# A change to a kernel

A Trainium2 kernel in raw Bass. Each change is traced through the code before it is run; then its result is given, and at the end why.

## The inputs

The reference program's inputs, by name, type and shape:

~~~text
L0_attn_hidden_states: float32 [16, 256, 128]
L0_attn_Wq: float32 [128, 128]
L0_attn_bq: float32 [128]
L0_attn_Wk: float32 [128, 128]
L0_attn_bk: float32 [128]
L0_attn_Wv: float32 [128, 128]
L0_attn_bv: float32 [128]
L0_attn_W1: float32 [128, 128]
L0_attn_b1: float32 [128]
L0_attn_W2: float32 [128, 16]
L0_attn_b2: float32 [16]
L0_ffn_router_w: float32 [32, 128]
L0_ffn_router_bias: float32 [32]
L0_ffn_gate_w: float32 [32, 128, 128]
L0_ffn_up_w: float32 [32, 128, 128]
L0_ffn_down_w: float32 [32, 128, 128]
L0_ffn_sgate_w: float32 [512, 128]
L0_ffn_sup_w: float32 [512, 128]
L0_ffn_sdown_w: float32 [128, 512]
L1_attn_ln1_g: float32 [128]
L1_attn_ln1_b: float32 [128]
L1_attn_ln2_g: float32 [128]
L1_attn_ln2_b: float32 [128]
L1_attn_time_decay: float32 [128]
L1_attn_time_first: float32 [128]
L1_attn_time_mix_k: float32 [128]
L1_attn_time_mix_v: float32 [128]
L1_attn_time_mix_r: float32 [128]
L1_attn_att_Wk: float32 [128, 128]
L1_attn_att_Wv: float32 [128, 128]
L1_attn_att_Wr: float32 [128, 128]
L1_attn_att_Wo: float32 [128, 128]
L1_attn_cm_k: float32 [128]
L1_attn_cm_r: float32 [128]
L1_attn_ffn_Wk: float32 [512, 128]
L1_attn_ffn_Wr: float32 [128, 128]
L1_attn_ffn_Wv: float32 [128, 512]
L1_ffn_shared_w1: float32 [512, 128]
L1_ffn_shared_w2: float32 [128, 512]
L1_ffn_experts_w1: float32 [8, 512, 128]
L1_ffn_experts_w2: float32 [8, 128, 512]
L1_ffn_gate_w: float32 [8, 128]
~~~

## The kernel

This version passes the check below. Parts that the changes do not touch are left out, as marked.

~~~python
import itertools
from contextlib import ExitStack
import numpy as np
import concourse.bass as bass
from concourse import mybir
F32 = mybir.dt.float32
F32R = mybir.dt.float32r
BF16 = mybir.dt.bfloat16
I32 = mybir.dt.int32
ALU = mybir.AluOpType
ACT = mybir.ActivationFunctionType
AX = mybir.AxisListType
P = 128
NB, T = 16, 256
TILES = NB * T // P
GROUPS = 8
TPG = TILES // GROUPS
GW = TPG * P
BPG = GW // T
TPB = T // P
N = TILES * P
HEADS, HD = 16, 8
HR = 32
LO, HI = 16, 16
VC = 2 * HD + 2
# ... lines 26 to 31 left out
CH_RWKV = 4
# ... lines 33 to 38 left out
FROM = 1
# ... lines 40 to 64 left out
class Chain:
    def __init__(self, eng, sem, base=0):
        self.eng, self.sem, self.base, self.n = eng, sem, base, 0
    def mark(self, ins):
        self.n += 1
        ins.then_inc(self.sem, 1)
    def wait(self):
        self.eng.wait_ge(self.sem, FROM + self.base + self.n)
    def link(self, ins):
        self.mark(ins)
        self.wait()
def build(nc, a, out):
    top = ExitStack()
    with top:
# ... lines 79 to 81 left out
        def ready_semaphores(n):
            engines = (nc.sync, nc.scalar, nc.vector, nc.gpsimd, nc.tensor)
            for i in range(n):
                ready.append(nc.alloc_semaphore(f"ready_{next(serial)}"))
                engines[i % len(engines)].sem_inc(ready[-1], FROM)
# ... lines 87 to 96 left out
        def renew_semaphores(pool):
            for x in spent:
                pool.sem_clear(x)
            for x in spent:
                pool.sem_inc(x, FROM)
# ... lines 102 to 105 left out
        h_tok = keep("h_tok", N)
        ident = keep("ident", P)
# ... lines 108 to 113 left out
        g_stats, g_mv = keep("g_stats", TPG * 6), keep("g_mv", TPG * 2)
# ... lines 115 to 131 left out
        def merge_steps(c, st, mean_, var_, tmp_, count):
# ... lines 133 to 136 left out
            c.wait()
# ... lines 138 to 141 left out
            c.wait()
            c.mark(nc.vector.tensor_scalar(tmp_, tmp_, count / 2, None, ALU.mult))
            yield
            c.wait()
            c.mark(nc.vector.tensor_tensor(var_, var_, tmp_, ALU.add))
            yield
            c.wait()
        def inverse_root_steps(c, y, v, tmp):
            c.mark(nc.vector.tensor_scalar(y.bitcast(I32), v.bitcast(I32), -0.5, ROOT_SEED, ALU.mult, ALU.add))
            yield
            for _ in range(ROOT_STEPS):
                c.wait()
                c.mark(nc.vector.tensor_tensor(tmp, y, y, ALU.mult))
                yield
                c.wait()
                c.mark(nc.vector.scalar_tensor_tensor(tmp, tmp, -0.5, v, ALU.mult, ALU.mult))
                yield
                c.wait()
                c.mark(nc.vector.scalar_tensor_tensor(y, tmp, 1.5, y, ALU.add, ALU.mult))
                yield
            c.wait()
# ... lines 163 to 169 left out
        def group_root_steps(c, st, mv, rstd_, var_, tmp):
# ... lines 171 to 173 left out
            c.wait()
# ... lines 175 to 177 left out
            c.wait()
            yield from inverse_root_steps(c, rstd_[:, :], var_[:, :], tmp)
        def group_stats(c, src, st):
            for t in range(TPG):
                c.mark(nc.vector.bn_stats(st[:, t * 6:t * 6 + 6], src[:, t * P:(t + 1) * P]))
        def group_root(c, src, st, mv, rstd_, var_):
            group_stats(c, src, st)
            c.wait()
# ... lines 186 to 196 left out
        with ExitStack() as s:
            x_loaded = [semaphore("x_loaded") for _ in range(XPARTS)]
            made = semaphore("constants_made")
            with nc.Block() as block:
# ... lines 201 to 212 left out
                def _(pool):
                    nc.gpsimd.memset(ident[:, :], 0.0).then_inc(made, 1)
# ... lines 215 to 219 left out
        with ExitStack() as c_weights:
            c_in = {n: c_weights.enter_context(nc.sbuf_tensor("c_" + n, [P, a[n].shape[1]], F32)) for n in RWKV_IN}
# ... lines 222 to 226 left out
def attention0(nc, a, env):
    x_tok, y_tok, h_tok = env["x_tok"], env["y_tok"], env["h_tok"]
    ident, ones = env["ident"], env["ones"]
    phase = ExitStack()
    with phase:
# ... lines 232 to 243 left out
        with ExitStack() as s:
            def tb(name, cols, dt=F32, rows=P):
                return s.enter_context(nc.sbuf_tensor(name, [rows, cols], dt))
# ... lines 247 to 277 left out
            with nc.Block() as block:
                @block.sync
                def _(sp):
# ... lines 281 to 284 left out
                    for i, n in enumerate("qk"):
                        sp.dma_start(w_qk[:, i * P:(i + 1) * P], a["W" + n]).then_inc(weights, 16)
# ... lines 287 to 305 left out
                def _(pe):
# ... lines 307 to 309 left out
                    for half in range(2):
# ... lines 311 to 322 left out
                        if not half:
                            env["transposes"](pe, h_tok, ps[6:8], rows_ready, fm_ps, fm_sb, range(GPH, GROUPS))
                        pe.wait_ge(qk_sb, FROM + (half + 1) * NQ)
                        for i in range(NTURN):
# ... lines 327 to 329 left out
                            for t in range(TPG):
                                o = (i * TPG + t) * P
                                last = nc.tensor.transpose(ps[2 + n % 2][:, t * P:(t + 1) * P],
                                                           qk_tok[:, o:o + P], ident[:, :])
                            last.then_inc(turned_ps, 1)
                    pe.wait_ge(turned_sb, FROM + 2 * NTURN)
                    def step(g, u):
# ... lines 337 to 350 left out
                        if not is_at(g, GROUPS):
                            pe.wait_ge(centred, FROM + g + 1)
                            pe.wait_ge(vt_sb, FROM + g)
                            for t in range(TPG):
                                last = nc.tensor.transpose(ps[7][:, t * P:(t + 1) * P],
                                                           v_cent[:, t * P:(t + 1) * P], ident[:, :])
# ... lines 357 to 359 left out
                def _(act):
                    for rows, first in ((slice(0, HR), 0), (slice(HR, PR), HR), (slice(PR, P), 0)):
                        nc.scalar.activation(pick[rows, :].rearrange("p (h t) -> p h t", t=P),
                                             ident[rows, first:first + HEADS].unsqueeze(2).broadcast_to(
                                                 [rows.stop - rows.start, HEADS, P]), ACT.Copy).then_inc(pick_made, 1)
                    nc.scalar.activation(q_parts[PR:P, :].rearrange("p (t c) -> p t c", c=P),
                                         env["zeros"][PR:P, :].unsqueeze(1).broadcast_to([P - PR, TILES, P]),
                                         ACT.Copy).then_inc(rows_cleared, 1)
                    with act.Fori(0, GROUPS // 2) as g2:
                        for u in range(2):
                            act.wait_ge(fm_ps, FROM + g2 * 2 + u + 1)
                            nc.scalar.activation(at(h_fm, g2 * (2 * GW) + u * GW, GW), ps[6 + u][:, :],
                                                 ACT.Copy).then_inc(fm_sb, 1)
                    for n in range(2 * NTURN):
# ... lines 374 to 376 left out
                        nc.scalar.activation(
                            dst[:, hq * TPG:(hq + 1) * TPG, half * NB // 2:(half + 1) * NB // 2, :],
                            ps[2 + n % 2][:, :].rearrange("p (h b t) -> p h b t", h=TPG, t=HI),
                            ACT.Copy).then_inc(turned_sb, 1)
                    act.wait_ge(weights, FROM + WLOADS * 16)
                    for g in range(GROUPS):
# ... lines 383 to 393 left out
                        nc.scalar.activation(v_tok[:, g * GW:(g + 1) * GW], ps[7][:, :], ACT.Copy).then_inc(vt_sb, 1)
                @block.vector
                def _(dve):
# ... lines 397 to 405 left out
                    def row_roots(half):
# ... lines 407 to 412 left out
                        c.wait()
                        yield from env["inverse_root_steps"](c, rstd[:, cols], spread[:, cols], env["root_tmp"][:, 0:HT])
                    def normed(g):
                        for t in range(g * TPG, (g + 1) * TPG):
                            last = nc.vector.tensor_scalar(h_tok[:, t * P:(t + 1) * P], x_tok[:, t * P:(t + 1) * P],
# ... lines 418 to 452 left out
                    def centre(g):
# ... lines 454 to 457 left out
                        c.wait()
# ... lines 459 to 467 left out
                        c.wait()
                        dve.sem_inc(centred, 1)
# ... lines 470 to 487 left out
        with ExitStack() as s:
            def tb(name, cols, dt=F32, rows=P):
                return s.enter_context(nc.sbuf_tensor(name, [rows, cols], dt))
            sem = lambda n: env["semaphore"](n)
            psq = [s.enter_context(nc.psum_tensor(f"ps_q{i}", [P, HQ * T], F32)) for i in range(2)]
            pso = [s.enter_context(nc.psum_tensor(f"ps_o{i}", [P, GW], F32)) for i in range(2 * TPB)]
# ... lines 494 to 499 left out
            rest = tb("rest", HEADS * VC)
# ... lines 501 to 523 left out
            with nc.Block() as block:
                @block.vector
                def _(dve):
# ... lines 527 to 542 left out
                    def constant_parts():
# ... lines 544 to 549 left out
                        c.wait()
# ... lines 551 to 590 left out
                    def step(b_, parity):
                        now, before = not is_at(b_, NB), not is_at(b_, 0)
                        if now:
# ... lines 594 to 596 left out
                        if now:
# ... lines 598 to 605 left out
                def _(act):
                    act.sem_inc(qk_sb, AHEAD)
                    with act.Fori(0, NB // AHEAD) as b4_:
                        for u in range(AHEAD):
                            b_ = b4_ * AHEAD + u
                            act.wait_ge(qk_rows, FROM + b4_ * AHEAD + u + 1)
                            nc.scalar.activation(q_parts[0:HR, bass.ds(b_ * T, T)], qn[u][0:HR, :], ACT.Copy)
                            act.wait_ge(parted, FROM + b4_ * AHEAD + u + 1)
                            nc.scalar.activation(hi_r[u][HR:PR, :], qn[u][HR:PR, :], ACT.Copy).then_inc(high_out, 1)
                            act.wait_ge(qk_ps, FROM + AHEAD + b4_ * AHEAD + u + 1)
                            for x, dst in enumerate((q_tok, k_tok)):
                                last = nc.scalar.activation(
                                    at(dst, b_ * (TPB * HEADS), TPB * HEADS).rearrange("p (u h) -> p u h", h=HEADS),
                                    pso[u][:, x * TPB * P:(x + 1) * TPB * P].rearrange(
                                        "p (u h) -> p u h", h=P)[:, :, 0:HEADS], ACT.Copy)
                            last.then_inc(qk_sb, 1)
                    act.wait_ge(ksum_ps, FROM + 1)
                    nc.scalar.activation(k_sum[:, :], pso[1][:, 0:NB * HEADS], ACT.Copy, scale=0.5).then_inc(ksum_sb, 1)
                    with act.Fori(0, NB // 2) as b2_:
                        for u in range(2):
                            nc.scalar.activation(k_neg[u][:, :], at(k_tok, b2_ * (2 * TPB * HEADS) + u * TPB * HEADS,
                                                                    TPB * HEADS),
                                                 ACT.Copy, scale=-1.0).then_inc(neg_ready, 1)
                            for j in range(TPB):
# ... lines 630 to 641 left out
                                nc.scalar.activation(part[:, :, 0, :], cols[:, :].rearrange(
                                    "p (h r) -> p h r", r=VC), ACT.Copy).then_inc(hi_ready, 1)
# ... lines 644 to 648 left out
                                nc.scalar.activation(part[:, :, 1, :], rest[:, :].rearrange(
                                    "p (h r) -> p h r", r=VC), ACT.Copy).then_inc(mid_ready, 1)
                                signs(1).then_inc(masks_act, 1)
                @block.gpsimd
                def _(pool):
# ... lines 654 to 656 left out
                    pool.sem_inc(parted, AHEAD)
# ... lines 658 to 669 left out
                    r3 = rest[:, :].rearrange("p (h r) -> p h r", r=VC)
# ... lines 671 to 694 left out
                    def step(b_, parity):
                        now, before = not is_at(b_, NB), not is_at(b_, 0)
                        if now:
# ... lines 698 to 707 left out
                        if now:
# ... lines 709 to 711 left out
                def _(pe):
                    pe.sem_inc(qk_ps, AHEAD)
                    pe.wait_ge(rows_cleared, 1 + 2 * AHEAD)
                    with pe.Fori(0, NB // AHEAD) as b4_:
                        for u in range(AHEAD):
                            pe.wait_ge(qk_rows, FROM + b4_ * AHEAD + u + 1)
                            pe.wait_ge(qk_sb, FROM + b4_ * AHEAD + u + 1)
                            for x, src in enumerate((qn[u], kn[u])):
                                for t in range(TPB):
                                    o = (x * TPB + t) * P
                                    last = nc.tensor.transpose(pso[u][:, o:o + P], src[:, t * P:(t + 1) * P],
                                                               ident[:, :])
# ... lines 724 to 770 left out
                    def step(b_, parity):
                        now, before = not is_at(b_, NB), not is_at(b_, 0)
                        if now:
# ... lines 774 to 777 left out
                        if now:
# ... lines 779 to 782 left out
                        if now:
# ... lines 784 to 788 left out
def routed(nc, a, env, layer):
    x_tok, y_tok, h_tok, ident = (env[n] for n in ("x_tok", "y_tok", "h_tok", "ident"))
# ... lines 791 to 817 left out
    with ExitStack() as s:
        def tb(name, cols, dt=F32, rows=P):
            return s.enter_context(nc.sbuf_tensor(pre + name, [rows, cols], dt))
        def bank(name, n=1):
# ... lines 822 to 910 left out
        def tile(x, t):
            return x[:, t * P:(t + 1) * P]
        def group(x, g):
            return x[:, g * GW:(g + 1) * GW]
        with nc.Block() as block:
            @block.sync
            def _(sp):
# ... lines 918 to 951 left out
                if not gated:
                    for g in range(GROUPS):
                        sp.wait_ge(x_ready, FROM + g + 1)
                        sp.dma_start(env["out"][g * BPG:(g + 1) * BPG].rearrange("b (u p) c -> p b u c", p=P),
                                     group(x_tok, g).rearrange("p (b u c) -> p b u c", u=TPB, c=P)).then_inc(
# ... lines 957 to 963 left out
            def _(pool):
# ... lines 965 to 984 left out
                for part in range(NP):
                    pool.wait_ge(placed, FROM + part + 1)
                    for t in range(part * PT, (part + 1) * PT):
                        for k in range(K):
                            nc.gpsimd.indirect_dma_start(
                                out=xs[part], out_offset=bass.IndirectOffsetOnAxis(ap=rows_of[:, t * K + k:t * K + k + 1], axis=0),
                                in_=tile(h_tok, t), in_offset=None, bounds_check=ROWS - 1).then_inc(scattered[t // TPG], 16)
# ... lines 992 to 1006 left out
            def _(pe):
                def turn(g):
# ... lines 1009 to 1011 left out
                    for t in range(TPG):
                        last = nc.tensor.transpose(ps_t[:, t * P:(t + 1) * P], tile(h_tok, g * TPG + t), ident[:, :])
# ... lines 1014 to 1035 left out
                def owners(part):
                    pe.wait_ge(owner_ready, FROM + part + 1)
                    nc.tensor.matmul(ps_l[0:1, 0:P], owner[:, :], ident[:, :], start=True, stop=True).then_inc(owner_ps, 1)
# ... lines 1039 to 1109 left out
                def turn_x(q):
# ... lines 1111 to 1115 left out
                    for t in range(TPG):
                        o = slice(t * P, (t + 1) * P)
                        last = nc.tensor.transpose(bank_x(q)[:, o], x_rows[q % XB][:, o], ident[:, :])
# ... lines 1119 to 1129 left out
                def turn_h(n):
                    pe.wait_ge(t_hidden, FROM + n + 1)
                    pe.wait_ge(y_sb, FROM + max(n + TURN_H - 1 - DOWN, 0))
                    for t in range(TPG):
                        o = slice(t * P, (t + 1) * P)
                        last = nc.tensor.transpose(bank_h(n)[:, o], hidden[n % HB][:, o], ident[:, :])
# ... lines 1136 to 1161 left out
                def turn_wide(n):
                    pe.wait_ge(t_hidden, FROM + n + 1)
                    pe.wait_ge(h_sb, FROM + max(n - 1, 0))
                    for i in range(CH1):
                        o = slice(i * P, (i + 1) * P)
                        last = nc.tensor.transpose(bank_h(n)[:, o], hidden[n % HB][:, o], ident[:, :])
# ... lines 1168 to 1210 left out
            def _(act):
# ... lines 1212 to 1217 left out
                def norm_x(g):
                    if g // 2 >= SCALED:
                        act.wait_ge(x_scaled, FROM + g // 2 + 1 - SCALED)
                    for t in range(g * TPG, (g + 1) * TPG):
                        last = nc.scalar.activation(tile(h_tok, t), tile(x_tok, t), ACT.Identity,
                                                    bias=shift_x[:, t:t + 1], scale=rstd[:, t:t + 1])
                    last.then_inc(h_ready, 1)
                def turned(g):
                    act.wait_ge(fm_ps, FROM + g + 1)
                    nc.scalar.activation(h_fm[g][:, :], ps_t[:, :], ACT.Copy).then_inc(fm_sb, 1)
                def high(g):
                    act.wait_ge(fm_sb, FROM + g + 1)
                    nc.scalar.activation(h_hi[g][:, :], h_fm[g][:, :], ACT.Copy).then_inc(hi_sb, 1)
# ... lines 1231 to 1290 left out
                def x_out(q):
                    act.wait_ge(x_ps, FROM + q + 1)
                    act.wait_ge(first_ps, FROM + max(q - 1, 0) * (1 if gated else TPG))
                    nc.scalar.activation((x_turned if gated else x_hi)[q % 2][:, :], bank_x(q)[:, :],
                                         ACT.Copy).then_inc(x_sb, 1)
# ... lines 1296 to 1305 left out
                def h_out(n):
                    act.wait_ge(h_ps, FROM + n + 1)
                    act.wait_ge(y_ps, FROM + max(n - TB + 1, 0))
                    nc.scalar.activation(h_turned[n % TB][:, :], bank_h(n)[:, :],
                                         ACT.Copy).then_inc(h_sb, 1)
                def y_out(q):
# ... lines 1312 to 1314 left out
                    nc.scalar.activation(y_rows[q % YB][:, :], bank_y(q)[:, :], ACT.Copy).then_inc(y_sb, 1)
# ... lines 1316 to 1337 left out
            def _(dve):
                c = Chain(dve, dve_own)
                cs, cr = Chain(dve, stats_own), Chain(dve, root_own)
                def add_x(g):
                    dve.wait_ge(y_normed, FROM + g + 1 - ADDED)
                    nc.vector.tensor_tensor(group(x_tok, g), group(x_tok, g), group(y_tok, g), ALU.add).then_inc(x_added, 1)
# ... lines 1344 to 1348 left out
                def x_scales(pair):
                    t0, t1 = 2 * pair * TPG, 2 * (pair + 1) * TPG
                    own_var, own_tmp = rstd[:, t0:t1], spread[:, t0:t1]
                    cs.wait()
# ... lines 1353 to 1355 left out
                    cr.wait()
# ... lines 1357 to 1385 left out
                def choose(part):
# ... lines 1387 to 1394 left out
                    c.wait()
# ... lines 1396 to 1402 left out
                    c.wait()
                    c.link(nc.vector.tensor_tensor(M, L[:, :, 0:E], R[:, :, 0:E], ALU.not_equal))
                    dve.sem_inc(mask_ready, 1)
# ... lines 1406 to 1413 left out
                def bases(part):
# ... lines 1415 to 1424 left out
                    dve.sem_inc(summed, 1)
                def place(part):
# ... lines 1427 to 1434 left out
                    c.wait()
                    c.link(nc.vector.tensor_scalar(rows_of[:, t0 * K:t1 * K].rearrange("p (t k) -> p t k", k=K),
                                                   P8[:, t0:t1, 0:K], -1.0, None, ALU.add))
                    dve.sem_inc(placed, 1)
                    c.link(nc.vector.tensor_reduce(owner[:, :], below[:, :], axis=AX.X, op=ALU.add))
                    c.link(nc.vector.tensor_scalar(owner[:, :], owner[:, :], float(E - 1), float(WE), ALU.min, ALU.mult))
                    dve.sem_inc(owner_ready, 1)
                def table(part):
# ... lines 1443 to 1447 left out
                    dve.sem_inc(table_read, 1)
# ... lines 1449 to 1463 left out
                def shared_out(g):
                    dve.wait_ge(sum_ps, FROM + (g + 1) * SH)
                    nc.vector.tensor_copy(group(y_tok, g), ps_sum[g % len(ps_sum)][:, :]).then_inc(sum_out, 1)
# ... lines 1467 to 1472 left out
                dve.sem_inc(y_scaled, 1)
# ... lines 1474 to 1556 left out
                cn, residuals = Chain(dve, normed), []
                def residual(g):
                    y = group(y_tok, g)
                    dve.wait_ge(combined, FROM + (g + 1) * TPG)
                    g_stats, g_mv, g_rstd = env["g_stats"], env["g_mv"], env["g_rstd"]
                    env["group_stats"](cn, y, g_stats)
                    yield
                    cn.wait()
                    yield from env["group_root_steps"](cn, g_stats, g_mv, g_rstd, env["g_var"], env["root_tmp"][:, 0:TPG])
                    for t in range(TPG):
                        cols = slice(t * P, (t + 1) * P)
                        cn.mark(nc.vector.tensor_scalar(y[:, cols], y[:, cols], g_mv[:, 2 * t:2 * t + 1], g_rstd[:, t:t + 1],
# ... lines 1569 to 1571 left out
                    cn.wait()
                    nc.vector.tensor_tensor(group(x_tok, g), group(x_tok, g), y, ALU.add).then_inc(x_ready, 1)
# ... lines 1574 to 1628 left out
def rwkv(nc, a, env):
    x_tok, y_tok, h_tok, ident = env["x_tok"], env["y_tok"], env["h_tok"], env["ident"]
    stats, mean, spread, root_tmp = (env[n] for n in ("stats", "mean", "spread", "root_tmp"))
    g_stats, g_mv, g_rstd, g_var = (env[n] for n in ("g_stats", "g_mv", "g_rstd", "g_var"))
    W1T = T + 1
    KINDS = 4
    names = ("k", "v", "r")
    with ExitStack() as s:
        def tb(name, cols, dt=F32, rows=P):
            return s.enter_context(nc.sbuf_tensor("c_" + name, [rows, cols], dt))
# ... lines 1639 to 1645 left out
        vec = env["c_in"]
        mats = {**vec, **{n: tb(n, CH_RWKV * P) for n in ("ffn_Wk", "ffn_Wv")}}
        rest_of = {n: tb(n + "_rest", 1) for n in ("time_mix_k", "time_mix_v", "time_mix_r", "cm_k", "cm_r")}
        now_W, was_W = ({n: tb(f"{x}_W{n}", P) for n in names} for x in ("now", "was"))
        decay, w_row = tb("decay", 1), tb("w_row", T)
        roots, root_of = tb("roots", 2 * TILES), tb("root_of", 2 * TILES)
        rstd, scale1 = roots[:, 0:TILES], roots[:, TILES:2 * TILES]
# ... lines 1653 to 1660 stand in the diff
        ex = pair("ex", KINDS * GW)
        wkv = pair("wkv", GW)
        a_st, b_st, num, den = tb("a_st", BPG * W1T), tb("b_st", BPG * W1T), tb("num", GW), tb("den", GW)
        kk = [tb(f"kk{i}", GW) for i in range(CH_RWKV)]
        gate, prod = tb("gate", GW), tb("prod", GW)
        ps_t = [bank(f"t{i}") for i in range(2)]
        ps_kvr = [bank(f"kvr{i}") for i in range(2)]
        ps_f = [bank(f"f{i}") for i in range(2)]
        ps_o, ps_v = bank("o"), bank("v")
        GPP, PT, GB = GROUPS // 2, TILES // 2, 2 * TPG
        rows_of0, weight0 = env["rows_of0"], env["weight0"]
        got = [tb(f"got{i}", K0 * P) for i in range(GB)]
        t_stats = tb("t_stats", TPG * 6)
        t_mv, t_rstd, t_var, t_shift = tb("t_mv", TPG * 2), tb("t_rstd", TPG), tb("t_var", TPG), tb("t_shift", TPG)
        t_tmp = tb("t_tmp", TPG)
# ... lines 1676 to 1682 stand in the diff
        gaps_made, widened, exped, wkv_ready, o_ps, o_sb = map(
            sem, ("gaps_made", "widened", "exped", "wkv_ready", "o_ps", "o_sb"))
        scaled2, rows2, fm2_ps, xc_ready, f_mixed = map(
            sem, ("scaled2", "rows2", "fm2_ps", "xc_ready", "f_mixed"))
        f_ps, f_sb, squared, v_ps, prod_ready, y_out, stats_done = map(
            sem, ("f_ps", "f_sb", "squared", "v_ps", "prod_ready", "y_out", "stats_done"))
# ... lines 1689 to 1693 left out
        FJ = CH_RWKV + 1
        def group(x, g):
            return x[:, g * GW:(g + 1) * GW]
        def tile(x, g, t):
            return x[:, (g * TPG + t) * P:(g * TPG + t + 1) * P]
        def col(x, g, t):
            return x[:, g * TPG + t:g * TPG + t + 1]
        with nc.Block() as block:
            @block.sync
            def _(sp):
                for n in ("ffn_Wk", "ffn_Wv"):
                    sp.dma_start(mats[n][:, :], a[n]).then_inc(loaded, 16)
                sp.wait_ge(loaded, FROM + 32)
            @block.vector
            def _(dve):
                c0 = Chain(dve, chain0)
                for x in (xa, xc):
                    for u in range(2):
                        c0.mark(nc.vector.memset(b3(x[u][:, :], W1T)[:, :, 0:1], 0.0))
                nc.vector.memset(b3(peak[:, :], W1T)[:, :, 0:1], NEVER)
                nc.vector.memset(b3(a_st[:, :], W1T)[:, :, 0:1], 0.0)
                nc.vector.memset(b3(b_st[:, :], W1T)[:, :, 0:1], 0.0)
                c0.mark(nc.vector.memset(w_row[:, :], 0.0))
                def row_scales(t0, t1):
                    cols = slice(t0, t1)
                    var = spread[:, cols]
                    env["merge_stats"](c0, stats[:, t0 * 6:t1 * 6], mean[:, cols], var, root_tmp[:, 0:t1 - t0], P // 2)
# ... lines 1721 to 1723 left out
                    c0.mark(nc.vector.tensor_scalar(of[:, 0], var, 1.0 / P, LN_EPS, ALU.mult, ALU.add))
                    c0.link(nc.vector.tensor_scalar(of[:, 1], var, (1.0 + LN_EPS) / P, LN_EPS * LN_EPS, ALU.mult, ALU.add))
                    yield
                    yield from env["inverse_root_steps"](c0, y, of, tmp)
                    c0.mark(nc.vector.scalar_tensor_tensor(shift0[:, cols], mean[:, cols], -1.0, rstd[:, cols], ALU.mult,
                                                           ALU.mult))
                    c0.link(nc.vector.scalar_tensor_tensor(shift1[:, cols], mean[:, cols], -1.0, scale1[:, cols], ALU.mult,
                                                           ALU.mult))
                    dve.sem_inc(scaled1, 1)
                for _ in row_scales(0, TILES // 2):
                    pass
                for n in rest_of:
                    c0.mark(nc.vector.tensor_scalar(rest_of[n][:, :], vec[n][:, :], -1.0, 1.0, ALU.mult, ALU.add))
                c0.wait()
                dve.sem_inc(rests_made, 1)
                for n in names:
                    W = mats["att_W" + n][:, :]
                    c0.mark(nc.vector.tensor_scalar(now_W[n][:, :], W, vec["time_mix_" + n][:, :], None, ALU.mult))
# ... lines 1742 to 1747 stand in the diff
                c0.link(nc.vector.tensor_tensor(turn_at[:, :], decay[:, :], vec["time_first"][:, :], ALU.add))
                c0.link(nc.vector.tensor_scalar(turn_back[:, :], turn_at[:, :], -1.0, None, ALU.mult))
                cp, co, cn = (Chain(dve, x) for x in (peak_own, out_own, norm_own))
                def mixed(src, name, dst):
                    return nc.vector.scalar_tensor_tensor(b3(dst[:, :]), b3(src[:, :], W1T)[:, :, 1:W1T], vec[name][:, :],
                                                          b3(rest[name][:, :]), ALU.mult, ALU.add)
# ... lines 1754 to 1761 stand in the diff
                    was = b3(peak[:, :], W1T)[:, :, 0:T]
                    dve.wait_ge(kvr_sb, FROM + 3 * g + 1)
                    dve.wait_ge(gaps_made, FROM + g)
                    for i in range(BPG):
                        cp.mark(nc.vector.tensor_tensor_scan(peak[:, i * W1T + 1:(i + 1) * W1T], w_row[:, :],
                                                             k[:, i * T:(i + 1) * T], NEVER, ALU.add, ALU.max))
                    cp.wait()
                    dve.wait_ge(widened, FROM + g)
                    nc.vector.scalar_tensor_tensor(b3(gaps[:, :]), k3, vec["time_first"][:, :], was, ALU.add,
                                                   ALU.subtract).then_inc(gaps_made, 1)
                def output_sums(g):
# ... lines 1773 to 1775 left out
                    for i in range(BPG):
                        cols = slice(i * T, (i + 1) * T)
                        co.mark(nc.vector.tensor_tensor_scan(b_st[:, i * W1T + 1:(i + 1) * W1T], carry[:, cols],
# ... lines 1779 to 1781 left out
                    co.wait()
                    co.mark(nc.vector.tensor_tensor(b3(den[:, :]), b3(keep_), b3(b_st[:, :], W1T)[:, :, 0:T], ALU.mult))
# ... lines 1784 to 1786 left out
                    co.wait()
                    co.mark(nc.vector.tensor_tensor(den[:, :], den[:, :], put, ALU.add))
                    yield
                    for i in range(BPG):
                        cols = slice(i * T, (i + 1) * T)
                        co.mark(nc.vector.tensor_tensor_scan(a_st[:, i * W1T + 1:(i + 1) * W1T], carry[:, cols],
                                                             add[:, cols], 0.0, ALU.mult, ALU.add))
                        yield
                    co.wait()
                    co.mark(nc.vector.tensor_tensor(b3(num[:, :]), b3(keep_), b3(a_st[:, :], W1T)[:, :, 0:T], ALU.mult))
# ... lines 1797 to 1799 left out
                    co.wait()
                    co.mark(nc.vector.tensor_tensor(num[:, :], num[:, :], put, ALU.add))
                    yield
                def output_ratio(g):
                    co.mark(nc.vector.reciprocal(den[:, :], den[:, :]))
                    co.wait()
                    co.link(nc.vector.scalar_tensor_tensor(num[:, :], kvr["r"][g % 2][:, :], 1.0, num[:, :], ALU.add, ALU.mult))
# ... lines 1807 to 1815 stand in the diff
                    yield
                    cn.wait()
                    yield from env["group_root_steps"](cn, g_stats, g_mv, g_rstd, g_var, mid_tmp[:, :])
                    nc.vector.scalar_tensor_tensor(shift2[:, :], g_mv[:, :].rearrange("p (t s) -> p t s", s=2)[:, :, 0], -1.0,
                                                   g_rstd[:, :], ALU.mult, ALU.mult).then_inc(scaled2, 1)
                def product(g):
                    dve.wait_ge(v_ps, FROM + g + 1)
                    dve.wait_ge(f_sb, FROM + FJ * (g + 1))
                    dve.wait_ge(y_out, FROM + g)
                    nc.vector.scalar_tensor_tensor(prod[:, :], gate[:, :], 1.0, ps_v[:, :], ALU.add,
# ... lines 1826 to 1831 stand in the diff
                    dve.wait_ge(y_out, FROM + g + 1)
                    for t in range(TPG):
                        o = (g * TPG + t) * 6
                        nc.vector.bn_stats(stats[:, o:o + 6], tile(y_tok, g, t)).then_inc(stats_done, 1)
                        yield
                ct = Chain(dve, tail_own)
                def gathered_in(j):
# ... lines 1839 to 1850 left out
                    ct.wait()
                    dve.sem_inc(combined, TPG)
                    env["group_stats"](ct, group(y_tok, g), t_stats)
                def tail_root(j):
                    ct.wait()
# ... lines 1856 to 1858 left out
                def tail_added(j):
                    g = GPP + j
                    dve.wait_ge(t_normed, FROM + j + 1)
                    ct.mark(nc.vector.tensor_tensor(group(x_tok, g), group(x_tok, g), group(y_tok, g), ALU.add))
                    yield
                    ct.wait()
# ... lines 1865 to 1868 left out
                    ct.wait()
                ce, cs = Chain(dve, front_own), Chain(dve, front_stats)
                def front_root(st, mean_, var, tmp_, shift_, done, cols):
# ... lines 1872 to 1874 left out
                    ce.wait()
# ... lines 1876 to 1881 left out
                def front_x(half):
                    t0, t1 = half * PT // 2, (half + 1) * PT // 2
                    cs.wait()
                    yield from front_root(stats[:, t0 * 6:t1 * 6], mean[:, t0:t1], x_rstd[:, t0:t1], spread[:, t0:t1],
                                          shift_x1[:, t0:t1], front_ready, slice(t0, t1))
                def front_added(*which):
                    for g in which:
                        dve.wait_ge(front_normed, FROM + g + 1)
                        nc.vector.tensor_tensor(group(x_tok, g), group(x_tok, g), group(y_tok, g),
# ... lines 1891 to 1903 left out
                for n in range(GROUPS + 3):
                    now = 0 <= n - 1 < GROUPS
                    together(output_sums(n - 1) if now else iter(()), tail_root(n - 1) if 0 <= n - 1 < GPP else iter(()),
# ... lines 1907 to 1913 left out
                    if now:
# ... lines 1915 to 1917 left out
                    together(attended(n - 1) if now else iter(()), second_stream(n),
# ... lines 1919 to 1926 left out
            def _(act):
                nc.scalar.activation(decay[:, :], vec["time_decay"][:, :], ACT.Exp).then_inc(derived, 1)
                def rows_in(g):
# ... lines 1930 to 1934 left out
                    for t in range(TPG):
                        last = nc.scalar.activation(tile(h_tok, g, t), tile(x_tok, g, t), ACT.Identity,
                                                    bias=col(shift0, g, t), scale=col(rstd, g, t))
                    last.then_inc(h_rows, 1)
                def shares(g, src, names_, ready, used):
                    act.wait_ge(ready, FROM + g + 1)
                    act.wait_ge(used, FROM + len(names_) * g)
                    for n in names_:
                        last = nc.scalar.activation(b3(rest[n][:, :]), b3(src[g % 2][:, :], W1T)[:, :, 0:T], ACT.Identity,
                                                    scale=rest_of[n][:, :])
                    return last
                def turned_in(g):
                    act.wait_ge(fm1_ps, FROM + g + 1)
                    act.wait_ge(kvr_ps, FROM + 3 * max(g - 1, 0))
                    nc.scalar.activation(b3(xa[g % 2][:, :], W1T)[:, :, 1:W1T], b3(ps_t[0][:, :]), ACT.Identity,
                                         bias=vec["ln1_b"][:, :], scale=vec["ln1_g"][:, :]).then_inc(xa_ready, 1)
                def kvr_in(g):
                    act.wait_ge(wkv_ready, FROM + max(g - 1, 0))
                    for i, n in enumerate(names):
                        act.wait_ge(kvr_ps, FROM + 3 * g + i + 1)
                        nc.scalar.activation(kvr[n][g % 2][:, :], ps_kvr[(3 * g + i) % 2][:, :],
                                             ACT.Tanh if n == "r" else ACT.Copy,
                                             scale=0.5 if n == "r" else 1.0).then_inc(kvr_sb, 1)
                def feed(g):
                    act.wait_ge(v_ps, FROM + g)
                    for i in range(FJ):
                        j = FJ * g + i
                        act.wait_ge(f_ps, FROM + j + 1)
                        if i < CH_RWKV:
                            nc.scalar.activation(kk[i][:, :], ps_f[j % 2][:, :], ACT.Relu).then_inc(f_sb, 1)
                        else:
                            act.wait_ge(prod_ready, FROM + g)
                            nc.scalar.activation(gate[:, :], ps_f[j % 2][:, :], ACT.Tanh, scale=0.5).then_inc(f_sb, 1)
# ... lines 1968 to 1970 left out
                def exps(g):
                    act.wait_ge(gaps_made, FROM + g + 1)
                    e = ex[g % 2]
                    nc.scalar.activation(e[:, 0:GW], gaps[:, :], ACT.Relu, bias=turn_back[:, :])
                    nc.scalar.activation(e[:, GW:2 * GW], gaps[:, :], ACT.Relu, scale=-1.0)
                    nc.scalar.activation(e[:, 2 * GW:3 * GW], gaps[:, :], ACT.Relu, bias=turn_at[:, :], scale=-1.0)
# ... lines 1977 to 1983 stand in the diff
                                                    bias=shift2[:, t:t + 1], scale=g_rstd[:, t:t + 1])
# ... lines 1985 to 1991 stand in the diff
                    act.wait_ge(front_scaled, FROM + 1)
                    for t in range(TPG):
                        last = nc.scalar.activation(tile(y_tok, g, t), tile(y_tok, g, t), ACT.Identity,
                                                    bias=col(shift_y1, g, t), scale=col(scale_y1, g, t))
                    last.then_inc(front_normed, 1)
                def front_norm_x(g):
                    act.wait_ge(front_ready, FROM + g // 2 + 1)
                    for t in range(TPG):
                        last = nc.scalar.activation(tile(h_tok, g, t), tile(x_tok, g, t), ACT.Identity,
# ... lines 2001 to 2012 left out
                for n in range(GROUPS + 2):
                    if n < GROUPS:
                        kvr_in(n)
                    if n + 1 < GROUPS:
                        rows_in(n + 1)
                    if 0 <= n - 1 < GPP:
                        tail_normed(n - 1)
                    if n + 1 < GROUPS:
# ... lines 2021 to 2026 stand in the diff
                        rows_mid(n - 1)
                        turned_mid(n - 1)
                        shares(n - 1, xc, FEEDS, xc_ready, f_mixed).then_inc(shared2, 1)
                    if n == GROUPS - 1:
                        for g in range(GPP - 1):
                            front_norm_y(g)
                    if n == GROUPS:
# ... lines 2034 to 2049 left out
            def _(pe):
                def turn(src, g, ready, bank_, read, done):
                    pe.wait_ge(ready, FROM + g + 1)
                    pe.wait_ge(read, FROM + g)
                    for t in range(TPG):
                        last = nc.tensor.transpose(bank_[:, t * P:(t + 1) * P], tile(src, g, t), ident[:, :])
                    last.then_inc(done, 1)
                def key_value_gate(g):
                    now, was = (b3(xa[g % 2][:, :], W1T)[:, :, i:i + T] for i in (1, 0))
                    pe.wait_ge(xa_ready, FROM + g + 1)
                    for i, n in enumerate(names):
                        j = 3 * g + i
                        pe.wait_ge(kvr_sb, FROM + max(j - 1, 0))
                        nc.tensor.matmul(ps_kvr[j % 2][:, :], now_W[n][:, :], now, start=True, stop=False)
                        nc.tensor.matmul(ps_kvr[j % 2][:, :], was_W[n][:, :], was, start=False,
# ... lines 2065 to 2079 stand in the diff
                                                    start=True, stop=True)
# ... lines 2081 to 2088 stand in the diff
                    for i in range(CH_RWKV):
                        pe.wait_ge(squared, FROM + CH_RWKV * g + i + 1)
                        for t in range(TPG):
                            o = slice(t * P, (t + 1) * P)
                            last = nc.tensor.matmul(ps_v[:, o], kk[i][:, o], mats["ffn_Wv"][:, i * P:(i + 1) * P],
                                                    start=(i == 0 and t == 0), stop=(i == CH_RWKV - 1),
# ... lines 2095 to 2097 left out
                pe.wait_ge(weights_made, FROM + 1)
                for n in range(GROUPS + 2):
                    if n < GROUPS:
                        key_value_gate(n)
                    if n + 1 < GROUPS:
# ... lines 2103 to 2108 stand in the diff
                        attention_out(n - 1)
                    if 0 <= n - 2 < GROUPS:
                        feed_in(n - 2, range(3, FJ))
                        feed_out(n - 2)
                    if 0 <= n - 1 < GROUPS:
                        turn(y_tok, n - 1, rows2, ps_t[1], xc_ready, fm2_ps)
def laid_out(d):
# ... lines 2116 to 2129 left out
    for n in ("ln1_g", "ln1_b", "ln2_g", "ln2_b", "time_decay", "time_first", "time_mix_k", "time_mix_v",
              "time_mix_r", "cm_k", "cm_r"):
        w[n] = f("L1_attn_" + n).reshape(P, 1)
    for n in ("att_Wk", "att_Wv", "att_Wr", "att_Wo", "ffn_Wk", "ffn_Wr"):
        w[n] = f("L1_attn_" + n).T
    w["ffn_Wv"] = f("L1_attn_ffn_Wv").T.reshape(CH_RWKV, P, P).transpose(1, 0, 2).reshape(P, -1)
# ... lines 2136 to 2152 left out
~~~

## The check

Each version is built for the chip and then run in the instruction-level simulator with its race detector on. The run must end, and the outputs must be finite and agree with the reference within bounds. A version can fail by a data race, a semaphore race, a deadlock, NaN or inf, wrong values, a read of memory that it has not written, or a refusal by the build. The simulator fills memory that was never written with NaN and refuses most reads of bytes that still belong to an earlier tile.

## Change 1, to the kernel above

~~~diff
--- before.py
+++ after.py
@@ -1653,8 +1653,9 @@
         shift1, shift0 = tb("shift1", TILES), tb("shift0", TILES)
         shift2, mid_tmp = tb("shift2", TPG), tb("mid_tmp", TPG)
         xa, xc = pair("xa", BPG * W1T), pair("xc", BPG * W1T)
-        f_mix = {n: tb("f_mix_" + n, GW) for n in "kr"}
-        rest = {n: tb("rest_of_" + n, GW) for n in ("cm_k", "cm_r")}
+        f_mix = {"k": tb("f_mix_k", GW)}
+        rest = {"cm_k": tb("rest_of_cm_k", GW)}
+        now_F, was_F = ({n: tb(f"{x}_F{n}", c) for n, c in (("r", P),)} for x in ("now", "was"))
         kvr = {n: pair(n, GW) for n in names}
         peak, gaps = tb("peak", BPG * W1T), tb("gaps", GW)
         turn_at, turn_back = tb("turn_at", 1), tb("turn_back", 1)
@@ -1676,7 +1677,7 @@
         gathered = [env["plain_semaphore"](f"c_gathered{i}") for i in range(GB)]
         combined, tail_own, t_scaled, t_normed = map(sem, ("combined", "tail_own", "t_scaled", "t_normed"))
         shared2, rests_made, weights_made = map(sem, ("shared2", "rests_made", "weights_made"))
-        FEEDS = ("cm_k", "cm_r")
+        FEEDS = ("cm_k",)
         loaded, derived, chain0, scaled1 = map(sem, ("loaded", "derived", "chain0", "scaled1"))
         rows1, h_rows, fm1_ps, xa_ready, kvr_ps, kvr_sb = map(
             sem, ("rows1", "h_rows", "fm1_ps", "xa_ready", "kvr_ps", "kvr_sb"))
@@ -1742,6 +1743,12 @@
                     c0.mark(nc.vector.tensor_scalar(was_W[n][:, :], W, rest_of["time_mix_" + n][:, :], None, ALU.mult))
                 c0.wait()
                 dve.sem_inc(weights_made, 1)
+                for n in now_F:
+                    W = mats["ffn_W" + n][:, :]
+                    c0.mark(nc.vector.tensor_scalar(now_F[n][:, :], W, vec["cm_" + n][:, :], None, ALU.mult))
+                    c0.mark(nc.vector.tensor_scalar(was_F[n][:, :], W, rest_of["cm_" + n][:, :], None, ALU.mult))
+                c0.wait()
+                dve.sem_inc(weights_made, 1)
                 dve.wait_ge(derived, FROM + 1)
                 c0.link(nc.vector.tensor_scalar(decay[:, :], decay[:, :], -1.0, None, ALU.mult))
                 c0.mark(nc.vector.tensor_scalar(w_row[:, :], w_row[:, :], decay[:, :], None, ALU.add))
@@ -1754,8 +1761,7 @@
                 def ffn_mix(g):
                     dve.wait_ge(shared2, FROM + g + 1)
                     dve.wait_ge(f_ps, FROM + FJ * g)
-                    for n in "kr":
-                        mixed(xc[g % 2], "cm_" + n, f_mix[n]).then_inc(f_mixed, 1)
+                    mixed(xc[g % 2], "cm_k", f_mix["k"]).then_inc(f_mixed, 1)
                 def peaks(g):
                     k = kvr["k"][g % 2]
                     k3 = b3(k[:, :])
@@ -1807,9 +1813,6 @@
                     nc.vector.scalar_tensor_tensor(wkv[g % 2][:, :], num[:, :], 0.5, den[:, :], ALU.mult,
                                                    ALU.mult).then_inc(wkv_ready, 1)
                 def attended(g):
-                    dve.wait_ge(o_ps, FROM + g + 1)
-                    dve.wait_ge(h_rows, FROM + g + 1)
-                    nc.vector.tensor_tensor(group(h_tok, g), ps_o[:, :], group(h_tok, g), ALU.add).then_inc(o_sb, 1)
                     dve.wait_ge(o_sb, FROM + g + 1)
                     dve.wait_ge(rows2, FROM + g)
                     env["group_stats"](cn, group(h_tok, g), g_stats)
@@ -1826,6 +1829,7 @@
                                                    ALU.mult).then_inc(prod_ready, 1)
                 def rows_out(g):
                     dve.wait_ge(prod_ready, FROM + g + 1)
+                    dve.wait_ge(o_sb, FROM + g + 1)
                     nc.vector.scalar_tensor_tensor(group(y_tok, g), prod[:, :], 0.5, group(h_tok, g), ALU.mult,
                                                    ALU.add).then_inc(y_out, 1)
                     yield
@@ -1977,7 +1981,11 @@
                     nc.scalar.activation(e[:, 3 * GW:4 * GW], gaps[:, :], ACT.Relu).then_inc(widened, 1)
                     act.wait_ge(widened, FROM + g + 1)
                     nc.scalar.activation(e[:, :], e[:, :], ACT.Exp, scale=-1.0).then_inc(exped, 1)
+                def summed_rows(g):
+                    act.wait_ge(o_ps, FROM + g + 1)
+                    nc.scalar.activation(group(h_tok, g), ps_o[:, :], ACT.Copy).then_inc(o_sb, 1)
                 def rows_mid(g):
+                    act.wait_ge(o_sb, FROM + g + 1)
                     act.wait_ge(scaled2, FROM + g + 1)
                     for t in range(TPG):
                         last = nc.scalar.activation(tile(y_tok, g, t), tile(h_tok, g, t), ACT.Identity,
@@ -1985,7 +1993,8 @@
                     last.then_inc(rows2, 1)
                 def turned_mid(g):
                     act.wait_ge(fm2_ps, FROM + g + 1)
-                    act.wait_ge(f_mixed, FROM + 2 * max(g - 1, 0))
+                    act.wait_ge(f_mixed, FROM + max(g - 1, 0))
+                    act.wait_ge(f_ps, FROM + FJ * max(g - 1, 0))
                     nc.scalar.activation(b3(xc[g % 2][:, :], W1T)[:, :, 1:W1T], b3(ps_t[1][:, :]), ACT.Identity,
                                          bias=vec["ln2_b"][:, :], scale=vec["ln2_g"][:, :]).then_inc(xc_ready, 1)
                 def front_norm_y(g):
@@ -2021,6 +2030,8 @@
                         turned_in(n + 1)
                     if n >= 2:
                         feed(n - 2)
+                    if 0 <= n - 1 < GROUPS:
+                        summed_rows(n - 1)
                     if n < GROUPS:
                         exps(n)
                     if 0 <= n - 1 < GROUPS:
@@ -2065,15 +2076,20 @@
                                          stop=True).then_inc(kvr_ps, 1)
                 def attention_out(g):
                     pe.wait_ge(wkv_ready, FROM + g + 1)
+                    pe.wait_ge(h_rows, FROM + g + 1)
                     pe.wait_ge(o_sb, FROM + g)
                     for t in range(TPG):
                         o = slice(t * P, (t + 1) * P)
-                        last = nc.tensor.matmul(ps_o[:, o], wkv[g % 2][:, o], mats["att_Wo"][:, :], start=True, stop=True)
+                        nc.tensor.matmul(ps_o[:, o], wkv[g % 2][:, o], mats["att_Wo"][:, :], start=True, stop=False)
+                        last = nc.tensor.matmul(ps_o[:, o], ident[:, :], tile(h_tok, g, t), start=False, stop=True)
                     last.then_inc(o_ps, 1)
                 def feed_in(g, chunks):
                     for i in chunks:
                         j = FJ * g + i
-                        pe.wait_ge(f_mixed, FROM + 2 * g + (2 if i == CH_RWKV else 1))
+                        if i < CH_RWKV:
+                            pe.wait_ge(f_mixed, FROM + g + 1)
+                        else:
+                            pe.wait_ge(xc_ready, FROM + g + 1)
                         pe.wait_ge(f_sb, FROM + max(j - 1, 0))
                         if i < CH_RWKV:
                             last = nc.tensor.matmul(ps_f[j % 2][:, :], mats["ffn_Wk"][:, i * P:(i + 1) * P], f_mix["k"][:, :],
@@ -2081,8 +2097,10 @@
                         else:
                             for t in range(TPG):
                                 o = slice(t * P, (t + 1) * P)
-                                last = nc.tensor.matmul(ps_f[j % 2][:, o], f_mix["r"][:, o], mats["ffn_Wr"][:, :],
-                                                        start=True, stop=True)
+                                at_ = t * P // T * W1T + t * P % T
+                                now, was = (xc[g % 2][:, at_ + u:at_ + u + P] for u in (1, 0))
+                                nc.tensor.matmul(ps_f[j % 2][:, o], now, now_F["r"][:, :], start=True, stop=False)
+                                last = nc.tensor.matmul(ps_f[j % 2][:, o], was, was_F["r"][:, :], start=False, stop=True)
                         last.then_inc(f_ps, 1)
                 def feed_out(g):
                     pe.wait_ge(prod_ready, FROM + g)
@@ -2103,6 +2121,7 @@
                         turn(y_tok, n + 1, rows1, ps_t[0], xa_ready, fm1_ps)
                     if n == 2:
                         pe.wait_ge(loaded, FROM + 32)
+                        pe.wait_ge(weights_made, FROM + 2)
                     if 0 <= n - 2 < GROUPS:
                         feed_in(n - 2, range(0, 3))
                     if 0 <= n - 1 < GROUPS:
~~~

### Trace

1. Hunks in order.
- Tiles: `f_mix` and `rest` lose their r entries; `now_F["r"]` and `was_F["r"]` [128,128] appear.
- `FEEDS` becomes `("cm_k",)`.
- The vector engine fills `now_F`/`was_F` and increments `weights_made` a second time.
- `ffn_mix` increments `f_mixed` once per group.
- `attended` loses its `o_ps` and `h_rows` waits and its add. `rows_out` gains an `o_sb` wait.
- ScalarE gains `summed_rows`, which copies `ps_o` into `h_tok`. `rows_mid` gains an `o_sb` wait.
- `turned_mid` waits on `f_mixed` at one per group, and on `f_ps`.
- `summed_rows(n - 1)` goes after `feed(n - 2)` and before `exps(n)`.
- `attention_out` accumulates `h_tok` through `ident`. `feed_in` waits by chunk, and chunk 4 reads `xc` directly with two matmuls.
- PE waits for `weights_made` at FROM + 2 when n == 2.

2. Sizes: TILES = 32, TPG = 4, GW = 512, BPG = 2, W1T = 257, FJ = 5. Two 2048-byte tiles go and two 512-byte tiles come. Space shrinks.

3. Who writes the operands of `now_F`? `W = mats["ffn_Wr"]` was already a legal key. It is absent from the two names added to `mats`, so it lies in `c_in`, as the `att_W` matrices do, which the vector engine reads just before. `vec["cm_r"]` is a [P,1] scalar, and `rest_of["cm_r"]` was finished at the `c0.wait()` before `rests_made`. Both products are marked, then `c0.wait()`, then `dve.sem_inc(weights_made, 1)`. PE waits FROM + 2 = 3 at n = 2, before its first `feed_in(0, ...)`. Both increments come from one in-order stream, the second after the first PE threshold's work is complete, so each threshold has one meaning. The load of `c_in` is in left-out lines.

4. Is the arithmetic of chunk 4 the same? Before: (xc_now·cm + xc_prev·(1−cm)) times Wr. The scale is per input channel, which is the partition of both `xc` and `ffn_Wr`, so it may move to the weight rows. `at_ = t * P // T * W1T + t * P % T` gives t=0: 0, t=1: 128, t=2: 257, t=3: 385. `was` at t=0 reads columns 0..127 and `now` 1..128; at t=3 `was` reads 385..512 and `now` 386..513, the last column of 514. At t=2 `was` starts at column 257, the zeroed pad of the second batch. The mix holds.

5. Who wrote the pad before PE reads it? The `memset` of `b3(x[u][:, :], W1T)[:, :, 0:1]` for xa and xc is `c0.mark`ed, and later `c0.wait()` precedes `weights_made`. PE waits on that. `turned_mid` writes only columns 1..256 of each batch. The rest of `xc` comes with `pe.wait_ge(xc_ready, FROM + g + 1)`. Closed.

6. Can `turned_mid(g)` overwrite `xc[g % 2]` under PE? The last PE reader of that half is chunk 4 of group g−2, whose increment is number 5(g−2)+5 = 5(g−1). The wait is `act.wait_ge(f_ps, FROM + FJ * max(g - 1, 0))`: for g=2 it needs 5, for g=7 it needs 30. Exact. The other readers: `ffn_mix(g-2)` is increment g−1 of `f_mixed`, matched by FROM + max(g−1, 0). `shares(g-2)` finished before it by `shared2`. Group 7 ends with 8 increments of `f_mixed`.

7. `f_mix["k"]` and `rest["cm_k"]`: `ffn_mix(g)` waits for 5g `f_ps`, so the chunks of g−1 have read `f_mix`. `shares` waits `FROM + len(names_) * g` = g, matching one increment per group. PE chunks 0..3 wait `f_mixed` g+1. Closed.

8. PSUM flags. In `attention_out`, for each o, start=True is followed at once by start=False on the same columns. The Trainium skill, "PSUM — Partial Sum Buffer", says `first_mm` clears the written bits of the whole bank but not its data. The next o clears the bits of a finished column block, and nothing is added there again. Chunk 4 has the same pattern. Outputs are 128 fp32 columns in one bank. `ident.T @ h` gives h in token rows, the orientation of `wkv.T @ Wo`. The sum matches the removed add.

9. The new accesses to `h_tok` and `ps_o`. PE waits `h_rows` g+1 before reading the tile; `summed_rows(g)` waits `o_ps` g+1, so PE has read `h_tok` and written `ps_o`. `attention_out(g+1)` waits `o_sb` g+1 before rewriting the bank. `attended`, `rows_mid` and `rows_out` each wait `o_sb` g+1. The vector engine's lost `h_rows` wait covered ScalarE's read of `x_tok`; the chain `h_rows` → PE → `o_ps` → ScalarE → `o_sb` carries it. A ScalarE copy of fp32 PSUM to SBUF is legal.

10. Deadlock: the new `o_sb` lies in ScalarE's queue, behind `feed(n - 2)`; `o_ps` came from PE. In trip n PE issues chunks 0..2 of n−2, `attention_out(n-1)`, chunks 3..4, `feed_out(n-2)`. Would `summed_rows(n-1)` be too late for PE? `attention_out(n-1)` needs `o_sb` n−1, from ScalarE's trip n−1. `feed(n-2)` needs `f_ps` through chunk 4, behind `attention_out(n-1)`, which needs only `wkv_ready` n. Trip 1: `summed_rows(0)` waits `o_ps` 1, `wkv_ready` 1, `exped` 1 from ScalarE trip 0. Trip 2: `feed(0)` waits on `weights_made` through PE, given at the start.

11. Does the vector engine, stopped in `attended(n-1)`, owe ScalarE something? `feed(n-2)` waits `v_ps` n−2 (`feed_out(n-3)`, PE trip n−1) and, at the gate, `prod_ready` n−2, which is `product(n-3)`. Before the change `attended` could proceed with the gate pending; now it cannot. If `product(n-3)` were queued behind `attended(n-1)` of trip n, a cycle would form from n = 3. Its call is in left-out lines, as is `second_stream`. The vector loop runs to GROUPS + 3, so some work lags by three; `rows_out`, a generator, fits either `together`. The printed lines do not place `product`, so no cycle is shown.

12. `ffn_mix(n-2)` must precede `attended(n-1)` already, since the old `o_ps` n wait stood behind PE chunks 0..2 of n−2. `squared` of group n−2 is not waited on by `feed(n-2)`: ScalarE writes separate `kk[i]`. `exps(n)` now stands behind `summed_rows(n-1)`; its product `exped` is needed for `wkv_ready` n+1, the next trip. `rows_mid(n-1)` needs `scaled2` n, from `attended(n-1)`, which needs `o_sb` n, issued earlier on ScalarE. No cycle there.

13. Weighing: data, counts, flags and indices all agree. The riskiest new access is PE's direct read of `xc`, closed by `act.wait_ge(f_ps, FROM + FJ * max(g - 1, 0))` and the `xc_ready` wait. The remaining exposure is the longer `o_sb` path against the unseen place of `product`, a possible deadlock. The forecast is a pass.

Verdict before the run: it passes the check (chance of passing: 75 in 100).

### Result

The version passed the check. It also gave the right result on a Trainium2 chip.

## Why change 1 passed

A near version failed with a data race:

~~~text
PsumBankConflict: PSUM bank conflict (core 0): Activation READ(c_ps_o) and the earlier DVE READ(c_ps_o) both use PSUM bank 6, partitions 0-31, and nothing orders them: the earlier instruction is DVE instruction #1204 and engine Activation is only synchronized with DVE instructions through #1200.
Prior Instruction I-9842 : DVE BNStats out=[dt.float32@g_stats_set+18:[[24, 128], [1, 6]]] in=[dt.float32@c_ps_o_set+384:[[512, 128], [1, 128]]]  update:S[ready_96]++1
Current Instruction I-10944 : ACT Activation wait:S[ready_80]>=2 out=[dt.float32@h_tok_set:[[4096, 128], [1, 512]]] in=[dt.float32@c_ps_o_set:[[512, 128], [1, 512]], 0, 1, 0] func=ActivationFunctionType.Copy  update:S[ready_81]++1
~~~

From that version to this one:

~~~diff
--- before.py
+++ after.py
@@ -1814,7 +1814,7 @@
                                                    ALU.mult).then_inc(wkv_ready, 1)
                 def attended(g):
-                    dve.wait_ge(o_ps, FROM + g + 1)
+                    dve.wait_ge(o_sb, FROM + g + 1)
                     dve.wait_ge(rows2, FROM + g)
-                    env["group_stats"](cn, ps_o[:, :], g_stats)
+                    env["group_stats"](cn, group(h_tok, g), g_stats)
                     yield
                     cn.wait()
@@ -2031,8 +2031,9 @@
                     if n >= 2:
                         feed(n - 2)
+                    if 0 <= n - 1 < GROUPS:
+                        summed_rows(n - 1)
                     if n < GROUPS:
                         exps(n)
                     if 0 <= n - 1 < GROUPS:
-                        summed_rows(n - 1)
                         rows_mid(n - 1)
                         turned_mid(n - 1)
@@ -2078,5 +2079,4 @@
                     pe.wait_ge(h_rows, FROM + g + 1)
                     pe.wait_ge(o_sb, FROM + g)
-                    pe.wait_ge(scaled2, FROM + g)
                     for t in range(TPG):
                         o = slice(t * P, (t + 1) * P)
~~~

The easiest place to break is bank `ps_o`, which used to have a single reader, the vector engine's add. Now ScalarE copies it in `summed_rows`, while the vector engine still needs the sum for `group_stats`. Two lines keep this right: `dve.wait_ge(o_sb, FROM + g + 1)` in `attended`, and statistics taken from `group(h_tok, g)`. ScalarE is then the only reader of the bank, and the vector engine starts after its copy has completed.

The near version waited on `o_ps` and ran `env["group_stats"](cn, ps_o[:, :], g_stats)`. Both engines were released by the same PE increment. The message names exactly that pair: I-9842, a BNStats reading `c_ps_o` at offset 384, the fourth tile, and I-10944, the ScalarE Copy into `h_tok`, both in bank 6. The Copy waits for a value of 2, so it is the copy of group 0.

The rule comes from the message and from the Trainium skill, "PSUM — Partial Sum Buffer": two engines may not use one bank and quadrant at once, reads against reads included. On a chip the near version could raise that error (not run).

PE's rewrite of the bank stays behind `pe.wait_ge(o_sb, FROM + g)`. Its direct reads of `xc` are covered by the `f_ps` wait in `turned_mid`.

The trace in hindsight. The forecast was right. Step 9 decided it: `attended` waits for `o_sb`, and `ps_o` passes from PE to ScalarE and back. It never asked whether two engines read the bank together, though its facts exclude that.

Step 9, "covered ScalarE's read of `x_tok`": this is true but incomplete. The removed wait stood before an add that reads and rewrites `group(h_tok, g)`, so it also ordered ScalarE's write of `h_tok`; the same chain carries that. Step 10, "needs only `wkv_ready` n": `attention_out(n-1)` also waits for `h_rows` n and `o_sb` n−1. Both come from earlier ScalarE trips, so the conclusion stands.

Steps 3 and 11 rested on left-out lines: the load of `c_in` and the call of `product`. The passing run settles the doubt about deadlock and the load as far as that run goes.

To carry over. When a PSUM result gains a copy on a second engine, check every remaining reader of that bank. A reader on another engine, released by the same matmul semaphore and with nothing else ordering it against the copy, conflicts in a shared bank and quadrant even if both only read, so order the two, for example by making it wait for the copy, as here, where it then reads the SBUF result.
